# A change to a kernel

A Trainium2 kernel in Tile for eight cores. Each change is traced through the code before it is run; then its result is given, and at the end why.

## The inputs

From the reference program:

~~~python
kernel_name = 'mk_adj_preln_d2_adj_512_76e627'
~~~

The reference program's inputs, by name, type and shape, before any split over the cores:

~~~text
x: bfloat16 [4096, 512]
adj: bfloat16 [4096, 4096]
L0_gnn_W: bfloat16 [512, 512]
L1_gnn_weight: bfloat16 [512, 512]
L1_gnn_bias: bfloat16 [512]
L1_gnn_node_w: bfloat16 [512, 1]
L1_gnn_edge_w: bfloat16 [512, 512]
~~~

## The kernel

This version passes the check below.

~~~python
import contextlib
from concourse import bass, mybir, masks
from concourse.replica_groups import get_cc_xor_peer_info
AF = mybir.ActivationFunctionType
OP = mybir.AluOpType
AX = mybir.AxisListType
BF = mybir.dt.bfloat16
F32 = mybir.dt.float32
NB = 4
CLIP = 0.99999988079071044921875
ZMAX = 8.31776618957519531250
LNSET = "natural_log_exp_and_others"
def input_shard_spec():
    c = ("core_a", "core_b", "hbm")
    return {"x": (c, None), "adj": (c, None)}
def kernel(tc, ins, outs):
    nc = tc.nc
    x, adj, out = ins["x"], ins["adj"], outs[0]
    with (
        tc.sbuf_pool(name="st", bufs=1) as st,
        tc.sbuf_pool(name="wk", bufs=1) as wk,
        tc.sbuf_pool(name="ov", bufs=1) as ov,
        tc.psum_pool(name="ps", bufs=1) as ps,
    ):
        xs = st.tile([128, NB, 512], BF, name="xs")
        w0 = ov.tile([128, 4, 512], BF, name="w0", offset=20480)
        we = ov.tile([128, 4, 512], BF, name="we", offset=65792)
        w1 = ov.tile([128, 4, 512], BF, name="w1", offset=69888)
        nw = st.tile([128, 512], BF, name="nw")
        bi = st.tile([128, 512], BF, name="bi")
        ab = [st.tile([128, 8, NB, 128], BF, name="ab%d" % b) for b in range(NB)]
        idb = st.tile([128, 128], BF, name="idb")
        idf = st.tile([128, 128], F32, name="idf")
        onf = st.tile([128, 128], F32, name="onf")
        cst = st.tile([128, 2], F32, name="cst")
        heA = [st.tile([128, 8, 512], BF, name="heA%d" % b) for b in range(NB)]
        supA = [st.tile([128, 8, 514], BF, name="supA%d" % b) for b in range(NB)]
        at = [ov.tile([128, 32, 128], BF, name="at%d" % b, offset=b * 8192) for b in range(NB)]
        xA = [ov.tile([128, 8, 516], BF, name="xA%d" % k, offset=32768 + k * 8256) for k in range(NB)]
        wu = ov.tile([128, 512], BF, name="wu", offset=0)
        nc.vector.memset(wu[:], 1.0)
        for k in range(NB):
            nc.sync.dma_start(out=xs[:, k, :], in_=x[k * 128:(k + 1) * 128, :])
            if k == 1:
                nc.sync.dma_start(out=w0[:], in_=ins["L0_gnn_W"].rearrange("(k p) d -> p k d", p=128))
        def behind(dma, ins_):
            if ins_ is not None:
                tc.add_manual_dep(dma.ins, ins_.ins.name, mybir.DependencyInfo(mybir.DependencyClass.Sync, mybir.DependencyReason.DATA), reason="queue order")
        def load_adj(b, after=None):
            behind(nc.sync.dma_start(out=ab[b][:].rearrange("p r k c -> p (r k c)"), in_=adj[b * 128:(b + 1) * 128, :]), after)
        def load_rest(after):
            behind(nc.sync.dma_start(out=we[:], in_=ins["L1_gnn_edge_w"].rearrange("(k p) d -> p k d", p=128)), after)
            behind(nc.sync.dma_start(out=w1[:], in_=ins["L1_gnn_weight"].rearrange("(k p) d -> p k d", p=128)), after)
            behind(nc.sync.dma_start(out=nw[:], in_=ins["L1_gnn_node_w"][:, :].rearrange("d o -> o d").broadcast_to([128, 512])), after)
            behind(nc.sync.dma_start(out=bi[:], in_=ins["L1_gnn_bias"][:].unsqueeze(0).broadcast_to([128, 512])), after)
        load_adj(0)
        load_adj(1)
        masks.make_identity(nc, idb[:])
        masks.make_identity(nc, idf[:])
        nc.vector.memset(onf[:], 1.0)
        nc.vector.memset(cst[:, 0:1], 1e-5)
        nc.vector.memset(cst[:, 1:2], 1.0)
        eps, one = cst[:, 0:1], cst[:, 1:2]
        nc.scalar.preload_act_table_set(LNSET)
        def small(name, n=1, bufs=2):
            return wk.tile([128, n], F32, name=name, tag=name, bufs=bufs)
        def tr_ps(name):
            return ps.tile([128, 1024], BF, name=name, tag="tr", bufs=2)
        def acc_ps(name):
            return ps.tile([128, 512], F32, name=name, tag="acc", bufs=4)
        def mm_ps(name):
            return ps.tile([128, 512], F32, name=name, tag="mm", bufs=2)
        shared = [t[:] for t in (*xA, *heA, *supA)]
        ET = mybir.EngineType
        with contextlib.ExitStack() as stk:
            stk.enter_context(tc.manual_schedule(engines={ET.PE, ET.DVE, ET.Activation, ET.Pool}))
            ccs = stk.enter_context(contextlib.ExitStack())
            cc = ccs.enter_context(tc.collective(replica_groups=[list(range(8))], shared_outs=shared, sems=12))
            sx, sh, ss = (cc.sems[4 * i:4 * i + 4] for i in range(3))
            def gather(dst, src, sem, pat="R p f -> S p R f"):
                n = cc.remote_dma_broadcast_einops(dst, src, remote_sem=sem, repeat=pat)
                cc.wait_inc(sem, n, acquire=[dst])
            mv = small("mv", 2 * NB, 1)
            hh = small("hh", NB, 1)
            qq = small("qq", NB, 1)
            h0 = {}
            t0s = {}
            mxp = {}
            hs = []
            def warm(n):
                wp = ps.tile([128, 512], F32, name="wp", tag="mm", bufs=2)
                for i in range(n):
                    nc.tensor.matmul(wp[:], wu[:, 0:128], wu[:], start=True, stop=True)
            warm(7)
            def stat(k):
                s6 = small("s6", 6)
                nc.vector.bn_stats(s6[:], xs[:, k, :])
                nc.vector.bn_aggr(mv[:, 2 * k:2 * k + 2], s6[:])
            def relu0(k):
                h = wk.tile([128, 512], BF, name="h", tag="h", bufs=3)
                nc.vector.tensor_scalar(h[:], xs[:, k, :], mv[:, 2 * k:2 * k + 1], 0.0, op0=OP.subtract, op1=OP.max)
                tp = tr_ps("tpx")
                for d in range(4):
                    nc.tensor.transpose(tp[:, d * 128:(d + 1) * 128], h[:, d * 128:(d + 1) * 128], idb[:])
                h0[k], t0s[k] = h, tp
            def sqh(k):
                jk2 = wk.tile([128, 512], BF, name="jk2", tag="jk2", bufs=1)
                nc.scalar.activation(jk2[:], h0[k][:], AF.Square, accum_out=hh[:, k:k + 1])
            def mxk(k):
                hT = wk.tile([128, 512], BF, name="hT", tag="hT", bufs=2)
                nc.vector.tensor_copy(hT[:], t0s[k][:, 0:512])
                mp = acc_ps("mxp") if k < 2 else mm_ps("mxp")
                for d in range(4):
                    nc.tensor.matmul(mp[:], hT[:, d * 128:(d + 1) * 128], w0[:, d, :], start=d == 0, stop=d == 3)
                mxp[k] = mp
            def sqm(k):
                jk2 = wk.tile([128, 512], BF, name="jk2", tag="jk2", bufs=1)
                nc.scalar.activation(jk2[:], mxp[k][:], AF.Square, accum_out=qq[:, k:k + 1])
            sent = {}
            def scal(p):
                ks = slice(2 * p, 2 * p + 2)
                vv = mv[:].rearrange("p (k t) -> p k t", t=2)[:, ks, 1]
                lnv = small("lnv", 2)
                nc.scalar.activation(lnv[:], vv, AF.Ln, bias=eps)
                r2 = small("r2", 2)
                nc.scalar.activation(r2[:], lnv[:], AF.Exp, scale=-1.0)
                yield
                xn2 = small("xn2", 2)
                nc.vector.tensor_mul(xn2[:], hh[:, ks], r2[:])
                nc.vector.tensor_scalar_max(xn2[:], xn2[:], 1e-20)
                yield
                lx = small("lx", 2)
                nc.scalar.activation(lx[:], xn2[:], AF.Ln)
                cx = small("cx", 2)
                nc.scalar.activation(cx[:], lx[:], AF.Exp, scale=0.5)
                yield
                nc.vector.tensor_scalar_min(cx[:], cx[:], CLIP)
                yield
                l1 = small("l1", 2)
                l2 = small("l2", 2)
                nc.scalar.activation(l1[:], cx[:], AF.Ln, bias=one)
                nc.scalar.activation(l2[:], cx[:], AF.Ln, bias=one, scale=-1.0)
                yield
                mn2 = small("mn2", 2)
                nz = small("nz", 2)
                nc.vector.tensor_mul(mn2[:], qq[:, ks], r2[:])
                nc.vector.tensor_scalar_max(mn2[:], mn2[:], 1e-20)
                nc.vector.tensor_scalar(nz[:], mn2[:], 1e-20, 0.5, op0=OP.is_gt, op1=OP.mult)
                lm = small("lm", 2)
                nc.scalar.activation(lm[:], mn2[:], AF.Ln)
                yield
                ar = small("ar", 4)
                nc.vector.tensor_sub(ar[:, 0:2], l1[:], l2[:])
                nc.vector.tensor_sub(ar[:, 2:4], l2[:], l1[:])
                dl = small("dl", 4)
                nc.vector.tensor_sub(dl[:, 0:2], lm[:], lx[:])
                nc.vector.scalar_tensor_tensor(dl[:, 2:4], lm[:], -1.0, lnv[:], op0=OP.mult, op1=OP.subtract)
                yield
                rr = small("rr", 4)
                nc.scalar.activation(rr[:], dl[:], AF.Exp, scale=0.5)
                yield
                ag = small("ag", 4)
                nc.vector.tensor_mul(ag[:, 0:2], rr[:, 0:2], ar[:, 0:2])
                nc.vector.tensor_mul(ag[:, 2:4], rr[:, 0:2], ar[:, 2:4])
                nc.vector.tensor_mul(nz[:], nz[:], rr[:, 2:4])
                ee = small("ee", 4)
                nc.scalar.activation(ee[:], ag[:], AF.Exp)
                yield
                cf = small("cf", 2)
                gm = small("gm", 2)
                nc.vector.tensor_sub(cf[:], ee[:, 0:2], ee[:, 2:4])
                nc.vector.tensor_add(gm[:], ee[:, 0:2], ee[:, 2:4])
                nc.vector.tensor_mul(cf[:], cf[:], nz[:])
                nc.vector.tensor_scalar(gm[:], gm[:], 0.5, 1e-15 - 1.0, op0=OP.mult, op1=OP.max)
                sks = []
                for j in range(2):
                    sk = ov.tile([128, 520], BF, name="xsend%d" % (2 * p + j), offset=24576 + (2 * p + j) * 1056)
                    nc.gpsimd.memset(sk[:, 258:260], 1.0)
                    nc.vector.tensor_copy(sk[:, 256:257], gm[:, j:j + 1])
                    sks.append(sk)
                for j in range(2):
                    nc.vector.tensor_sub(sks[j][:, 257:258], gm[:, j:j + 1], sks[j][:, 256:257])
                for j in range(2):
                    k = 2 * p + j
                    d = sks[j][:].rearrange("p (s c) -> p s c", s=2)[:, :, 0:256]
                    m = mxp[k][:].rearrange("p (s c) -> p s c", s=2)
                    if j == 0:
                        sent[k] = nc.scalar.mul(d, m, cf[:, j:j + 1])
                    else:
                        sent[k] = nc.vector.tensor_scalar_mul(d, m, cf[:, j:j + 1])
                for j in range(2):
                    gather(xA[2 * p + j][:], sks[j][:, 0:516], sx[2 * p + j])
                yield
            def trp(b, k, tag="tr"):
                tp = ps.tile([128, 1024], BF, name="tpa", tag=tag, bufs=4 if tag == "acc" else 2)
                for r in range(8):
                    nc.tensor.transpose(tp[:, r * 128:(r + 1) * 128], ab[b][:, r, k, :], idb[:])
                return at[b][:, k * 8:(k + 1) * 8, :].rearrange("p r c -> p (r c)"), tp
            def trans(b, ks=range(NB), eng=None, tag="tr"):
                for k in ks:
                    tp = ps.tile([128, 1024], BF, name="tpa", tag=tag, bufs=2)
                    for r in range(8):
                        nc.tensor.transpose(tp[:, r * 128:(r + 1) * 128], ab[b][:, r, k, :], idb[:])
                    dst = at[b][:, k * 8:(k + 1) * 8, :].rearrange("p r c -> p (r c)")
                    if (k % 2 if eng is None else eng):
                        nc.scalar.copy(dst, tp[:])
                    else:
                        nc.vector.tensor_copy(dst, tp[:])
            def step(g, n=1):
                for _ in range(n):
                    while next(g, 1) == 0:
                        pass
            def both(ga, na, gb, nb):
                while na > 0 or nb > 0:
                    if na > 0:
                        na -= next(ga, 99) != 0
                    if nb > 0:
                        nb -= next(gb, 99) != 0
            stat(0)
            relu0(0)
            sqh(0)
            warm(1)
            stat(1)
            relu0(1)
            sqh(1)
            mxk(0)
            g = scal(0)
            step(g)
            mxk(1)
            sqm(0)
            step(g)
            stat(2)
            step(g)
            step(g)
            sqm(1)
            relu0(2)
            step(g)
            e1 = trp(0, 1, "acc")
            step(g)
            step(g)
            mxk(2)
            e2 = trp(0, 2, "acc")
            step(g)
            step(g)
            step(g, 99)
            load_adj(2, sent[1])
            def blocks(dst, src):
                for p in range(4):
                    for a in range(4):
                        (nc.sync if (p + a) % 2 else nc.gpsimd).dma_start(out=dst[32 * a:32 * a + 32, p * 1024:(p + 1) * 1024], in_=src[32 * p:32 * p + 32, a * 1024:(a + 1) * 1024])
            def turn(dst, src, t0):
                return nc.vector.transpose(dst[:].rearrange("p (a i t) -> p t a i", a=4, t=32)[:, t0:t0 + 8], src.rearrange("p (t a j) -> p t a j", t=8, a=4))
            a5 = {}
            def transd(b, a, t0, t1):
                if a + t0 == 0:
                    a5[b] = ov.tile([128, 4096], BF, name="a5_%d" % b, offset=73984 + 8192 * (b - 2))
                i = nc.vector.transpose(
                    a5[b][:].rearrange("p (a i t) -> p a t i", a=4, t=32)[:, a, t0:t1],
                    ab[b][:].rearrange("p r k (a j) -> p a (r k) j", a=4)[:, a, t0:t1])
                if t1 == 32:
                    for p in range(4):
                        (nc.sync if p % 2 else nc.gpsimd).dma_start(out=at[b][32 * a:32 * a + 32, p * 8:(p + 1) * 8, :].rearrange("j t c -> j (t c)"), in_=a5[b][32 * p:32 * p + 32, a * 1024:(a + 1) * 1024])
                return i
            accs = {}
            def aggr(b, k, rr=range(8)):
                if k == 0:
                    accs[b] = tuple(ps.tile([128, 512], F32, name=n, tag="tr" if b == 2 else "acc", bufs=2 if b == 2 else 4) for n in ("accL", "accR"))
                aL, aR = accs[b]
                for r in rr:
                    lw = at[b][:, k * 8 + r, :] if b < 2 else at[b][:].rearrange("p t c -> p (t c)").rearrange("p (c t) -> p t c", t=32)[:, r * 4 + k]
                    s, e = k + r == 0, k * 8 + r == 31
                    nc.tensor.matmul(aL[:, 0:259], lw, xA[k][:, r, 0:259], start=s, stop=e)
                    nc.tensor.matmul(aR[:, 0:256], lw, xA[k][:, r, 260:516], start=s, stop=e)
            def evac(e, eng=None):
                (eng or nc.vector.tensor_copy)(e[0], e[1][:])
            e0 = trp(0, 0)
            e3 = trp(0, 3, "acc")
            f1 = trp(1, 1, "acc")
            sqh(2)
            sqm(2)
            evac(e0, nc.scalar.copy)
            stat(3)
            relu0(3)
            f0 = trp(1, 0)
            g = scal(1)
            step(g)
            sqh(3)
            mxk(3)
            evac(f1, nc.scalar.copy)
            evac(e2)
            evac(e1)
            step(g)
            step(g)
            step(g)
            evac(f0)
            evac(e3)
            step(g)
            sqm(3)
            aggr(0, 0)
            step(g)
            aggr(1, 0)
            step(g, 99)
            nsc = [small("nsc%d" % b, 1, 1) for b in range(NB)]
            x2, heS, supS = {}, {}, {}
            def latex(b):
                x2[b] = ov.tile([128, 512], F32, name="x2_%d" % b, offset=73984 + b * 2048)
            def late(b):
                heS[b] = ov.tile([128, 512], BF, name="heS%d" % b, offset=82176 + b * 1024)
                supS[b] = ov.tile([128, 514], BF, name="supS%d" % b, offset=86272 + b * 1056)
            hts = {}
            def mida(b):
                aL, aR = accs[b]
                rs = wk.tile([128, 512], F32, name="rs", tag="rs", bufs=2)
                jk2 = wk.tile([128, 512], BF, name="jk2", tag="jk2", bufs=1)
                n2 = small("n2", 2)
                nc.scalar.activation(jk2[:, 0:256], aL[:, 0:256], AF.Square, accum_out=n2[:, 0:1])
                yield 0
                nc.scalar.activation(jk2[:, 256:512], aR[:, 0:256], AF.Square, accum_out=n2[:, 1:2])
                yield 0
                da = small("da", 3)
                pos = small("pos")
                sg = small("sg")
                rd = small("rd")
                rd2 = small("rd2")
                ha = small("ha")
                nc.vector.tensor_copy(da[:, 1:3], aL[:, 257:259])
                yield 0
                nc.vector.tensor_add(da[:, 0:1], aL[:, 256:257], da[:, 1:2])
                yield 0
                nc.vector.tensor_scalar(ha[:], da[:, 2:3], 0.0, 2.0, op0=OP.is_ge, op1=OP.mult)
                yield 0
                nc.vector.tensor_scalar(pos[:], da[:, 0:1], 0.0, 2.0, op0=OP.is_ge, op1=OP.mult)
                yield 0
                nc.vector.tensor_scalar_add(ha[:], ha[:], -1.0)
                yield 0
                nc.vector.tensor_scalar_add(pos[:], pos[:], -1.0)
                yield 0
                nc.vector.tensor_mul(sg[:], pos[:], ha[:])
                yield 0
                nc.vector.tensor_scalar(rd[:], da[:, 0:1], pos[:], 1e-10, op0=OP.mult, op1=OP.max)
                yield 0
                nc.vector.tensor_scalar(ha[:], da[:, 2:3], ha[:], 0.5, op0=OP.mult, op1=OP.mult)
                yield 0
                nc.vector.reciprocal(rd[:], rd[:])
                yield 0
                nc.scalar.activation(rs[:, 0:256], aL[:, 0:256], AF.Relu, scale=sg[:])
                yield 0
                nc.vector.tensor_scalar(rs[:, 256:512], aR[:, 0:256], sg[:], 0.0, op0=OP.mult, op1=OP.max)
                yield 0
                nc.vector.scalar_tensor_tensor(rd2[:], rd[:], -1.0, rd[:], op0=OP.mult, op1=OP.mult)
                yield 0
                yield 1
                pp = small("pp")
                q2 = small("q2", 2)
                sqr = small("sqr")
                nc.vector.tensor_scalar(sqr[:], n2[:, 0:1], n2[:, 1:2], rd2[:], op0=OP.add, op1=OP.mult)
                yield 0
                nc.vector.tensor_scalar(q2[:, 0:1], sqr[:], 1.0, 1e-10, op0=OP.add, op1=OP.max)
                yield 0
                nc.vector.tensor_scalar(q2[:, 1:2], sqr[:], -1.0, 1e-37, op0=OP.mult, op1=OP.max)
                yield 0
                yield 1
                lq = small("lq", 2)
                nc.scalar.activation(lq[:], q2[:], AF.Ln)
                yield 0
                sq = small("sq", 2)
                nc.scalar.activation(sq[:], lq[:], AF.Exp, scale=0.5)
                yield 0
                jk3 = wk.tile([128, 512], BF, name="jk2", tag="jk2", bufs=1)
                nc.scalar.activation(jk3[:], rs[:], AF.Square, accum_out=pp[:])
                yield 0
                yield 1
                f = small("f")
                nc.vector.tensor_scalar_add(f[:], sq[:, 0:1], 1.0)
                yield 0
                nc.vector.reciprocal(f[:], f[:])
                yield 0
                na = small("na")
                nc.vector.tensor_scalar(na[:], f[:], sq[:, 1:2], 1e-10, op0=OP.mult, op1=OP.max)
                yield 0
                c = small("c")
                nc.vector.tensor_scalar_min(c[:], na[:], CLIP)
                yield 0
                nc.vector.reciprocal(na[:], na[:])
                yield 0
                t1 = small("t1")
                nc.vector.tensor_scalar(t1[:], f[:], rd[:], na[:], op0=OP.mult, op1=OP.mult)
                yield 0
                yield 1
                la = small("la")
                lb = small("lb")
                nc.scalar.activation(la[:], c[:], AF.Ln, bias=one)
                yield 0
                nc.scalar.activation(lb[:], c[:], AF.Ln, bias=one, scale=-1.0)
                yield 0
                nc.vector.tensor_scalar_max(pp[:], pp[:], 1e-37)
                yield 0
                rp = small("rp")
                nc.scalar.activation(rp[:], pp[:], AF.Ln)
                yield 0
                nc.scalar.activation(rp[:], rp[:], AF.Exp, scale=0.5)
                yield 0
                yield 1
                z = small("z")
                nc.vector.tensor_scalar(z[:], la[:], lb[:], ha[:], op0=OP.subtract, op1=OP.mult)
                yield 0
                kz = small("kz", 2)
                nc.vector.tensor_scalar(kz[:, 0:1], z[:], ZMAX, t1[:], op0=OP.min, op1=OP.mult)
                yield 0
                un = small("un")
                nc.vector.tensor_scalar(un[:], kz[:, 0:1], rp[:], 1e-10, op0=OP.mult, op1=OP.max)
                yield 0
                nc.vector.tensor_scalar_mul(kz[:, 1:2], kz[:, 0:1], -1.0)
                yield 0
                yield 1
                ev = small("ev")
                nc.scalar.activation(ev[:], un[:], AF.Exp, scale=-2.0)
                yield 0
                yield 1
                dn = small("dn")
                nc.vector.scalar_tensor_tensor(dn[:], ev[:], 1.0, un[:], op0=OP.add, op1=OP.mult)
                yield 0
                nu = small("nu")
                nc.vector.tensor_scalar(nu[:], ev[:], kz[:, 1:2], kz[:, 0:1], op0=OP.mult, op1=OP.add)
                yield 0
                nc.vector.reciprocal(dn[:], dn[:])
                yield 0
                nc.vector.tensor_mul(nu[:], nu[:], dn[:])
                yield 0
                yield 1
                nc.vector.scalar_tensor_tensor(x2[b][:], rs[:], nu[:], xs[:, b, :], op0=OP.mult, op1=OP.add)
                yield 0
                s6 = small("s6", 6)
                nc.vector.bn_stats(s6[:], x2[b][:])
                yield 0
                m2 = small("m2", 2)
                nc.vector.bn_aggr(m2[:], s6[:])
                yield 0
                yield 1
                lv = small("lv")
                nc.scalar.activation(lv[:], m2[:, 1:2], AF.Ln, bias=eps)
                yield 0
                rsd = small("rsd")
                nc.scalar.activation(rsd[:], lv[:], AF.Exp, scale=-0.5)
                yield 0
                yield 1
                nmr = small("nmr")
                nc.vector.scalar_tensor_tensor(nmr[:], m2[:, 0:1], -1.0, rsd[:], op0=OP.mult, op1=OP.mult)
                yield 0
                h = wk.tile([128, 512], BF, name="h", tag="h", bufs=3)
                nc.scalar.activation(h[:], x2[b][:], AF.Relu, bias=nmr[:], scale=rsd[:])
                yield 0
                nc.gpsimd.tensor_tensor(x2[b][:], x2[b][:], bi[:], op=OP.add)
                yield 0
                hs.append(h)
            tps = {}
            def midt(b):
                tp = ps.tile([128, 1024], BF, name="tph", tag="mm", bufs=2)
                for d in range(4):
                    nc.tensor.transpose(tp[:, d * 128:(d + 1) * 128], hs[b][:, d * 128:(d + 1) * 128], idb[:])
                tps["t", b] = tp
            def midtc(b):
                hT = wk.tile([128, 512], BF, name="hT", tag="hT", bufs=2)
                nc.scalar.copy(hT[:], tps["t", b][:, 0:512])
                hts[b] = hT
            def midb(b):
                hT = hts[b]
                hp = mm_ps("hp")
                for m in range(4):
                    for d in range(4):
                        nc.tensor.matmul(hp[:, m * 128:(m + 1) * 128], we[:, d, m * 128:(m + 1) * 128], hT[:, d * 128:(d + 1) * 128], start=d == 0, stop=d == 3)
                tps["b", b] = hp
            def midbc(b):
                nc.scalar.copy(heS[b][:], tps["b", b][:])
                gather(heA[b][:], heS[b][:], sh[b])
            prs = {}
            def nodew(b):
                pr = ov.tile([128, 512], F32, name="pr", tag="pr", bufs=2, offset=55296)
                nc.gpsimd.tensor_tensor(pr[:], hs[b][:], nw[:], op=OP.mult)
                prs[b] = pr
            def nodes(b):
                nc.gpsimd.tensor_copy(supS[b][:, 512:513], nsc[b][:])
                nc.gpsimd.tensor_tensor(supS[b][:, 513:514], nsc[b][:], supS[b][:, 512:513], op=OP.subtract)
            def midc(b):
                hT = hts[b]
                sp = mm_ps("sp")
                for d in range(4):
                    nc.tensor.matmul(sp[:], hT[:, d * 128:(d + 1) * 128], w1[:, d, :], start=d == 0, stop=d == 3)
                tps["c", b] = sp
            def midcc(b):
                nc.scalar.copy(supS[b][:, 0:512], tps["c", b][:])
            def midcn(b):
                for c in {2: [], 3: [2, 3]}.get(b, [b]):
                    jk = wk.tile([128, 512], BF, name="jk", tag="jk", bufs=1)
                    nc.scalar.activation(jk[:], prs[c][:], AF.Identity, accum_out=nsc[c][:])
                if b == NB - 1:
                    nodes(2)
                    gather(supA[2][:], supS[2][:], ss[2])
                if b != 2:
                    nodes(b)
                    gather(supA[b][:], supS[b][:], ss[b])
            es = {}
            cm = [small("cm%d" % b, 8, 1) for b in range(NB)]
            mks = {}
            def mask(b, k):
                mk = ov.tile([128, 8, 128], BF, name="mk", tag="mk", bufs=3, offset=49152)
                nc.vector.tensor_scalar(mk[:], ab[b][:, :, k, :], 0.0, -9e15, op0=OP.is_le, op1=OP.mult)
                mks[b, k] = mk
            epo = {}
            def edgep(b, k):
                if (b, k) not in mks:
                    mask(b, k)
                es[b, k] = ov.tile([128, 1024], F32, name="es%d_%d" % (b, k), offset=(b % 3) * 16384 + k * 4096)
                for f in range(2):
                    ep = ps.tile([128, 512], F32, name="ep", tag="tr" if b == 1 and k < 2 else "acc", bufs=2 if b == 1 and k < 2 else 4)
                    for m in range(4):
                        nc.tensor.matmul(ep[:], heS[b][:, m * 128:(m + 1) * 128], heA[k][:, 4 * f:4 * f + 4, m * 128:(m + 1) * 128], start=m == 0, stop=m == 3)
                    epo[b, k, f] = ep
            def edged(b, k, g=None, n=2):
                for f in range(2):
                    nc.vector.tensor_tensor_reduce(
                        es[b, k][:, f * 512:(f + 1) * 512], epo[b, k, f][:], mks[b, k][:, 4 * f:4 * f + 4, :].rearrange("p r c -> p (r c)"),
                        1.0, -3e38, OP.add, OP.max, accum_out=cm[b][:, 2 * k + f:2 * k + f + 1])
                    if g is not None:
                        step(g, n)
            def edge(b, k, g=None, n=2):
                edgep(b, k)
                edged(b, k, g, n)
            natt = []
            def node():
                sa = small("sa", 32, 1)
                for k in range(NB):
                    nc.vector.tensor_add(sa[:, k * 8:(k + 1) * 8], supA[k][:, :, 512], supA[k][:, :, 513])
                m1 = small("m1", 1, 1)
                nc.vector.tensor_reduce(m1[:], sa[:], axis=AX.X, op=OP.max)
                yield
                tpm = mm_ps("tpm")
                nc.tensor.transpose(tpm[0:1, 0:128], m1[:], idf[:])
                g1 = small("g1", 1, 1)
                nc.vector.tensor_reduce(g1[0:1, :], tpm[0:1, 0:128], axis=AX.X, op=OP.max, negate=True)
                yield
                bp = mm_ps("bp")
                nc.tensor.matmul(bp[:, 0:1], onf[0:1, :], g1[0:1, :], start=True, stop=True)
                ng = small("ng", 1, 1)
                nc.vector.tensor_copy(ng[:], bp[:, 0:1])
                se = small("se", 1, 1)
                nc.scalar.activation(sa[:], sa[:], AF.Exp, bias=ng[:], accum_out=se[:])
                for b in range(NB):
                    a = small("natt%d" % b, 1, 1)
                    nc.scalar.activation(a[:], nsc[b][:], AF.Exp, bias=ng[:])
                    natt.append(a)
                yield
                tb = mm_ps("tb")
                nc.tensor.matmul(tb[:, 0:1], onf[:], se[:], start=True, stop=True)
                rt = small("rt", 1, 1)
                nc.vector.reciprocal(rt[:], tb[:, 0:1])
                for b in range(NB):
                    nc.vector.tensor_mul(natt[b][:], natt[b][:], rt[:])
                yield
            pvs = {}
            dss = {}
            nms = {}
            pts = {}
            ebs = {}
            ebf = {}
            def negmax(b):
                if b not in nms:
                    nms[b] = small("nm", 1, 4)
                    nc.vector.tensor_reduce(nms[b][:], cm[b][:], axis=AX.X, op=OP.max, negate=True)
                    dss[b] = small("ds", 4, 4)
            def expo(b, k):
                negmax(b)
                n = 4 * b + k
                if b == 3 and k < 3:
                    eb = ov.tile([128, 8, 128], BF, name="eb3", tag="eb3", bufs=3, offset=49152)
                elif b == 3 or n % 9 < 5:
                    eb = ov.tile([128, 8, 128], BF, name="eb", tag="eb", bufs=5, offset=55296)
                elif n % 9 < 7:
                    eb = wk.tile([128, 8, 128], BF, name="ebr", tag="rs", bufs=2)
                else:
                    eb = xs[:].rearrange("p k (r c) -> p (k r) c", c=128)[:, 8 * (n % 9 - 7):8 * (n % 9 - 6), :]
                nc.scalar.activation(eb[:].rearrange("p r c -> p (r c)") if n % 9 < 7 or b == 3 else xs[:].rearrange("p k c -> p (k c)")[:, 1024 * (n % 9 - 7):1024 * (n % 9 - 6)], es[b, k][:], AF.Exp, bias=nms[b][:], accum_out=dss[b][:, k:k + 1])
                ebs[b, k] = eb
                ebf[b, k] = eb[:].rearrange("p r c -> p (r c)") if n % 9 < 7 or b == 3 else xs[:].rearrange("p k c -> p (k c)")[:, 1024 * (n % 9 - 7):1024 * (n % 9 - 6)]
            def mula(b, k):
                eb = ebs[b, k]
                (nc.gpsimd if b < 2 else nc.vector).tensor_tensor(eb[:], eb[:], ab[b][:, :, k, :], op=OP.mult)
            def tran(b, k):
                eb = ebs[b, k]
                tp = tr_ps("tpp")
                for r in range(8):
                    nc.tensor.transpose(tp[:, r * 128:(r + 1) * 128], eb[:, r, :], idb[:])
                pt = ov.tile([128, 1024], BF, name="pt", tag="pt", bufs=4, offset=65792)
                if k % 2:
                    nc.vector.tensor_copy(pt[:], tp[:])
                else:
                    nc.scalar.copy(pt[:], tp[:])
                pts[b, k] = pt
            p5, p6 = {}, {}
            def trand(b, k):
                if k == 0:
                    p5[b] = ov.tile([128, 4096], BF, name="p5_%d" % b, offset=16384 if b == 2 else 82176)
                    p6[b] = ov.tile([128, 4096], BF, name="p6_%d" % b, offset=24576 if b == 2 else 32768)
                turn(p5[b], ebf[b, k], 8 * k)
                if k == NB - 1:
                    blocks(p6[b], p5[b])
            dens = {}
            obs = []
            def fin(b, c0, c1, pv):
                n = c1 - c0
                ob = ov.tile([128, n], BF, name="ob%d" % len(obs), offset=40960 + 1024 * len(obs))
                nc.vector.scalar_tensor_tensor(ob[:], pv[:, 0:n], dens[b][:], x2[b][:, c0:c1], op0=OP.mult, op1=OP.add)
                dst = heA[b][:].rearrange("p r c -> p (r c)")[:, 8 * c0:8 * c1].rearrange("p (r c) -> p r c", r=8)
                obs.append((ob, dst, out.rearrange("(r k p) d -> k p r d", p=128, k=NB)[b][:, :, c0:c1]))
            def pvm(b, k, c0=0, c1=512):
                if k == 0:
                    pvs[b] = mm_ps("pv")
                pv = pvs[b]
                for r in range(8):
                    lw = pts[b, k][:, r * 128:(r + 1) * 128] if b < 2 else p6[b][:].rearrange("p (c t) -> p t c", t=32)[:, k * 8 + r]
                    nc.tensor.matmul(pv[:, 0:c1 - c0], lw, supA[k][:, r, c0:c1], start=k + r == 0, stop=k * 8 + r == 31)
                if k == NB - 1:
                    if c0 == 0:
                        den = small("den", 1, 4)
                        nc.vector.tensor_reduce(den[:], dss[b][:], axis=AX.X, op=OP.add)
                        nc.vector.reciprocal(den[:], den[:])
                        nc.vector.tensor_mul(den[:], den[:], natt[b][:])
                        dens[b] = den
                    fin(b, c0, c1, pv)
            def run(*gs):
                live = list(gs)
                while live:
                    live = [q for q in live if next(q, live) is not live]
            trans(1, (2,), 1)
            aggr(0, 1)
            transd(2, 0, 0, 32)
            trans(1, (3,), 0)
            aggr(1, 1)
            for q in range(1, 4):
                last = transd(2, q, 0, 32)
            aggr(0, 2)
            aggr(0, 3)
            for b in range(NB):
                latex(b)
                late(b)
            g0 = mida(0)
            pieces = iter([(a, t) for a in range(4) for t in (0, 16)])
            def piece(n):
                for _ in range(n):
                    a, t = next(pieces)
                    transd(3, a, t, t + 16)
            load_adj(3, last)
            step(g0, 3)
            load_rest(last)
            aggr(1, 2)
            aggr(1, 3)
            step(g0, 1)
            piece(4)
            step(g0, 1)
            piece(4)
            g1 = mida(1)
            step(g0, 2)
            next(g1)
            next(g1)
            step(g0, 1)
            both(g0, 1, g1, 1)
            step(g0, 1)
            step(g1, 2)
            step(g0, 99)
            step(g1, 2)
            for k in range(NB):
                aggr(2, k)
            g2 = mida(2)
            aggr(3, 0)
            aggr(3, 1)
            midt(0)
            midtc(0)
            step(g1, 1)
            next(g2)
            next(g2)
            step(g1, 3)
            aggr(3, 2, range(4))
            midb(0)
            aggr(3, 2, range(4, 8))
            midbc(0)
            nodew(0)
            step(g1, 99)
            step(g2, 2)
            aggr(3, 3)
            mask(0, 0)
            midc(0)
            midt(1)
            midtc(1)
            midcc(0)
            step(g2, 4)
            midb(1)
            midbc(1)
            nodew(1)
            step(g2, 99)
            midcn(0)
            nodew(2)
            mask(1, 0)
            mask(0, 1)
            g3 = mida(3)
            next(g3)
            next(g3)
            edgep(0, 0)
            midc(1)
            edgep(1, 0)
            midt(2)
            midtc(2)
            step(g3, 2)
            edged(0, 0)
            step(g3, 2)
            midcc(1)
            midcn(1)
            edged(1, 0)
            midb(2)
            midbc(2)
            step(g3, 2)
            edge(0, 1, g3, 3)
            step(g3, 99)
            nodew(3)
            edge(1, 1)
            midc(2)
            midcc(2)
            midcn(2)
            edge(2, 0)
            edge(2, 1)
            midt(3)
            midtc(3)
            edge(0, 2)
            midb(3)
            midbc(3)
            midc(3)
            midcc(3)
            midcn(3)
            steps = [(b, k) for b in range(NB) for k in range(NB)]
            edge(1, 2)
            edge(2, 2)
            edge(0, 3)
            expo(0, 0)
            mula(0, 0)
            edge(1, 3)
            for k in range(1, 4):
                expo(0, k)
                mula(0, k)
            gn = node()
            step(gn)
            expo(1, 0)
            mula(1, 0)
            edge(2, 3)
            step(gn)
            expo(1, 1)
            mula(1, 1)
            edge(3, 0)
            step(gn)
            expo(1, 2)
            mula(1, 2)
            edge(3, 1)
            step(gn)
            expo(1, 3)
            mula(1, 3)
            expo(2, 0)
            tran(0, 0)
            edge(3, 2)
            mula(2, 0)
            trand(2, 0)
            tran(0, 1)
            edge(3, 3)
            negmax(3)
            expo(2, 1)
            ccs.close()
            cc2 = stk.enter_context(tc.collective(replica_groups=[list(range(8))], shared_outs=[t[:] for t in heA], sems=6))
            so = cc2.sems
            for n in range(12):
                if n == 0:
                    expo(2, 2)
                    expo(2, 3)
                elif n < 5:
                    expo(3, n - 1)
                if n < 6:
                    tran(*steps[n + 2])
                if n < 7:
                    mula(*steps[n + 9])
                    trand(*steps[n + 9])
                pvm(*steps[n], 0, 512 if n < 8 else 256)
            for b, c0 in ((2, 256), (3, 0), (3, 256)):
                for k in range(NB):
                    pvm(b, k, c0, c0 + 256)
            def peer(core, arm):
                return get_cc_xor_peer_info(core, core % 8, node_id_4=arm.node_id_4)
            for arm in tc.SwitchCoreId([ET.Pool, ET.SP]):
                me = arm.logical % 8
                to = peer(arm.logical, arm)
                for i, (ob, dst, rows) in enumerate(obs):
                    cc2.remote_dma(dst[:, me, :], ob[:], remote_sem=so[i], pid=to.peer_pid, routing_id=to.peer_routing_id, dma_engine_mask=to.peer_dma_mask)
                if me == 0:
                    total = sum(bin(peer(arm.logical + r, arm).peer_dma_mask).count("1") for r in range(8))
                    for i, (ob, dst, rows) in enumerate(obs):
                        cc2.wait_inc(so[i], total, acquire=[dst])
                        nc.sync.dma_start(out=rows, in_=dst)
~~~

## The check

Each version is built for the chip and then run in the instruction-level simulator with its race detector on. The run must end, and the outputs must be finite and agree with the reference within bounds. A version can fail by a data race, a semaphore race, a deadlock, NaN or inf, wrong values, a read of memory that it has not written, or a refusal by the build. The simulator fills memory that was never written with NaN and refuses most reads of bytes that still belong to an earlier tile. Tile gives a tile its slot at its first write; tiles of one tag take their slots in the order in which the code first writes them, while other ready work may be reordered; a deadlock over slots is found when the kernel is built.

## Change 1, to the kernel above

~~~diff
--- before.py
+++ after.py
@@ -86,7 +86,7 @@
             h0 = {}
             t0s = {}
             mxp = {}
-            hs = []
+            hs = {}
             def warm(n):
                 wp = ps.tile([128, 512], F32, name="wp", tag="mm", bufs=2)
                 for i in range(n):
@@ -210,6 +210,9 @@
                 for _ in range(n):
                     while next(g, 1) == 0:
                         pass
+            def op(g):
+                if next(g, 2) == 1:
+                    next(g, 2)
             def both(ga, na, gb, nb):
                 while na > 0 or nb > 0:
                     if na > 0:
@@ -452,7 +455,7 @@
                 yield 0
                 nc.gpsimd.tensor_tensor(x2[b][:], x2[b][:], bi[:], op=OP.add)
                 yield 0
-                hs.append(h)
+                hs[b] = h
             tps = {}
             def midt(b):
                 tp = ps.tile([128, 1024], BF, name="tph", tag="mm", bufs=2)
@@ -472,6 +475,7 @@
                 tps["b", b] = hp
             def midbc(b):
                 nc.scalar.copy(heS[b][:], tps["b", b][:])
+            def midbg(b):
                 gather(heA[b][:], heS[b][:], sh[b])
             prs = {}
             def nodew(b):
@@ -523,6 +527,17 @@
                         1.0, -3e38, OP.add, OP.max, accum_out=cm[b][:, 2 * k + f:2 * k + f + 1])
                     if g is not None:
                         step(g, n)
+            def edgeph(b, k, f, tag):
+                if f == 0:
+                    es[b, k] = ov.tile([128, 1024], F32, name="es%d_%d" % (b, k), offset=(b % 3) * 16384 + k * 4096)
+                ep = ps.tile([128, 512], F32, name="ep", tag=tag, bufs=2 if tag == "tr" else 4)
+                for m in range(4):
+                    nc.tensor.matmul(ep[:], heS[b][:, m * 128:(m + 1) * 128], heA[k][:, 4 * f:4 * f + 4, m * 128:(m + 1) * 128], start=m == 0, stop=m == 3)
+                epo[b, k, f] = ep
+            def edgedh(b, k, f):
+                nc.vector.tensor_tensor_reduce(
+                    es[b, k][:, f * 512:(f + 1) * 512], epo[b, k, f][:], mks[b, k][:, 4 * f:4 * f + 4, :].rearrange("p r c -> p (r c)"),
+                    1.0, -3e38, OP.add, OP.max, accum_out=cm[b][:, 2 * k + f:2 * k + f + 1])
             def edge(b, k, g=None, n=2):
                 edgep(b, k)
                 edged(b, k, g, n)
@@ -643,101 +658,308 @@
             for b in range(NB):
                 latex(b)
                 late(b)
-            g0 = mida(0)
             pieces = iter([(a, t) for a in range(4) for t in (0, 16)])
             def piece(n):
                 for _ in range(n):
                     a, t = next(pieces)
                     transd(3, a, t, t + 16)
+            aggr(1, 2)
             load_adj(3, last)
-            step(g0, 3)
             load_rest(last)
-            aggr(1, 2)
+            g0 = mida(0)
+            op(g0)
+            op(g0)
+            op(g0)
+            op(g0)
+            op(g0)
+            op(g0)
+            op(g0)
+            op(g0)
+            op(g0)
+            op(g0)
+            op(g0)
+            op(g0)
+            op(g0)
+            op(g0)
+            op(g0)
+            op(g0)
+            op(g0)
+            op(g0)
             aggr(1, 3)
-            step(g0, 1)
-            piece(4)
-            step(g0, 1)
-            piece(4)
+            op(g0)
+            op(g0)
+            op(g0)
+            op(g0)
+            op(g0)
+            op(g0)
+            op(g0)
+            op(g0)
+            op(g0)
+            op(g0)
+            op(g0)
+            op(g0)
+            op(g0)
+            op(g0)
+            op(g0)
+            op(g0)
+            op(g0)
+            aggr(2, 0)
+            op(g0)
             g1 = mida(1)
-            step(g0, 2)
-            next(g1)
-            next(g1)
-            step(g0, 1)
-            both(g0, 1, g1, 1)
-            step(g0, 1)
-            step(g1, 2)
+            op(g1)
+            piece(1)
+            op(g1)
+            op(g0)
+            op(g1)
+            piece(1)
+            op(g1)
+            piece(1)
+            aggr(2, 1)
+            op(g1)
+            piece(1)
+            op(g1)
+            piece(1)
+            op(g1)
+            piece(1)
+            aggr(2, 2)
+            op(g1)
+            piece(1)
+            op(g1)
+            piece(1)
+            op(g1)
+            op(g0)
+            op(g0)
+            op(g0)
+            op(g1)
+            op(g1)
+            op(g1)
+            aggr(2, 3)
+            op(g0)
+            op(g1)
+            op(g1)
+            op(g0)
+            op(g1)
+            op(g0)
+            op(g1)
+            op(g0)
+            op(g1)
+            op(g0)
+            g2 = mida(2)
+            op(g2)
+            aggr(3, 0)
+            op(g1)
+            op(g1)
+            op(g1)
+            op(g1)
+            op(g1)
+            op(g1)
+            op(g0)
+            op(g1)
+            op(g1)
+            op(g2)
+            op(g2)
+            op(g1)
+            op(g2)
+            op(g1)
+            op(g2)
+            op(g0)
+            op(g2)
+            op(g1)
+            op(g2)
+            op(g2)
             step(g0, 99)
-            step(g1, 2)
-            for k in range(NB):
-                aggr(2, k)
-            g2 = mida(2)
-            aggr(3, 0)
+            op(g1)
+            op(g2)
+            op(g2)
             aggr(3, 1)
+            op(g2)
+            op(g2)
+            op(g1)
+            op(g1)
+            op(g1)
+            op(g1)
+            op(g2)
+            op(g2)
+            op(g1)
+            op(g1)
+            op(g2)
+            op(g1)
+            op(g2)
+            op(g1)
+            op(g1)
+            op(g1)
+            op(g2)
+            op(g2)
+            op(g1)
             midt(0)
+            op(g1)
+            op(g2)
+            op(g2)
+            op(g2)
+            aggr(3, 2)
+            op(g2)
+            op(g1)
             midtc(0)
-            step(g1, 1)
-            next(g2)
-            next(g2)
-            step(g1, 3)
-            aggr(3, 2, range(4))
+            op(g2)
+            op(g1)
+            op(g2)
+            op(g1)
+            op(g2)
+            op(g2)
+            op(g1)
+            op(g2)
+            op(g2)
+            op(g1)
+            op(g2)
+            op(g2)
+            step(g1, 99)
             midb(0)
-            aggr(3, 2, range(4, 8))
+            mask(0, 0)
+            mask(1, 0)
+            op(g2)
+            op(g2)
+            op(g2)
+            midt(1)
+            mask(0, 1)
             midbc(0)
+            aggr(3, 3)
+            op(g2)
+            op(g2)
+            op(g2)
+            midtc(1)
+            midbg(0)
+            op(g2)
+            op(g2)
+            op(g2)
+            op(g2)
+            op(g2)
+            op(g2)
+            midb(1)
             nodew(0)
-            step(g1, 99)
-            step(g2, 2)
-            aggr(3, 3)
-            mask(0, 0)
+            g3 = mida(3)
+            op(g3)
+            op(g2)
+            op(g3)
+            op(g3)
+            op(g2)
+            op(g3)
             midc(0)
-            midt(1)
-            midtc(1)
+            op(g3)
+            op(g3)
+            op(g2)
+            op(g3)
+            nodew(1)
+            op(g3)
+            midbc(1)
+            op(g3)
+            op(g3)
+            op(g3)
+            op(g3)
+            op(g2)
+            op(g3)
+            op(g3)
+            midc(1)
+            op(g2)
+            op(g3)
             midcc(0)
-            step(g2, 4)
-            midb(1)
-            midbc(1)
-            nodew(1)
+            midbg(1)
+            op(g3)
+            op(g3)
+            op(g3)
             step(g2, 99)
+            edgeph(1, 0, 0, 'acc')
+            midcc(1)
+            midcn(1)
+            midt(2)
+            edgedh(1, 0, 0)
+            edgeph(1, 0, 1, 'acc')
             midcn(0)
             nodew(2)
-            mask(1, 0)
-            mask(0, 1)
-            g3 = mida(3)
-            next(g3)
-            next(g3)
-            edgep(0, 0)
-            midc(1)
-            edgep(1, 0)
-            midt(2)
+            op(g3)
+            op(g3)
+            op(g3)
+            edgeph(0, 0, 0, 'tr')
+            op(g3)
+            op(g3)
+            edgedh(1, 0, 1)
             midtc(2)
-            step(g3, 2)
-            edged(0, 0)
-            step(g3, 2)
-            midcc(1)
-            midcn(1)
-            edged(1, 0)
+            op(g3)
+            op(g3)
+            edgeph(0, 1, 0, 'tr')
+            op(g3)
+            op(g3)
+            op(g3)
+            edgedh(0, 0, 0)
+            op(g3)
+            op(g3)
+            midc(2)
+            op(g3)
+            edgedh(0, 1, 0)
+            op(g3)
+            op(g3)
+            op(g3)
+            edgeph(0, 0, 1, 'acc')
+            op(g3)
+            midcc(2)
+            op(g3)
+            op(g3)
+            op(g3)
+            op(g3)
             midb(2)
+            op(g3)
+            edgedh(0, 0, 1)
+            op(g3)
+            op(g3)
+            edgeph(0, 1, 1, 'acc')
             midbc(2)
-            step(g3, 2)
-            edge(0, 1, g3, 3)
+            mask(1, 1)
+            mask(2, 0)
+            midbg(2)
+            edgeph(2, 0, 0, 'acc')
+            op(g3)
+            edgedh(0, 1, 1)
+            edgeph(2, 0, 1, 'acc')
+            edgedh(2, 0, 0)
+            mask(2, 1)
+            edgeph(2, 1, 0, 'tr')
+            edgedh(2, 0, 1)
+            op(g3)
+            edgeph(2, 1, 1, 'tr')
+            op(g3)
+            edgedh(2, 1, 0)
+            op(g3)
+            op(g3)
             step(g3, 99)
+            edgeph(1, 1, 0, 'acc')
+            edgedh(2, 1, 1)
+            midt(3)
+            edgedh(1, 1, 0)
+            edgeph(1, 1, 1, 'acc')
+            midtc(3)
             nodew(3)
-            edge(1, 1)
-            midc(2)
-            midcc(2)
-            midcn(2)
-            edge(2, 0)
-            edge(2, 1)
-            midt(3)
-            midtc(3)
-            edge(0, 2)
             midb(3)
+            edgedh(1, 1, 1)
+            mask(0, 2)
+            midc(3)
             midbc(3)
-            midc(3)
+            mask(1, 2)
+            mask(2, 2)
+            midbg(3)
+            edgeph(1, 2, 0, 'acc')
             midcc(3)
             midcn(3)
+            edgeph(0, 2, 0, 'acc')
+            edgedh(1, 2, 0)
+            edgeph(0, 2, 1, 'tr')
+            edgedh(0, 2, 0)
+            edgeph(1, 2, 1, 'tr')
+            edgedh(0, 2, 1)
+            edgeph(2, 2, 0, 'acc')
+            edgedh(1, 2, 1)
+            edgeph(2, 2, 1, 'acc')
+            edgedh(2, 2, 0)
+            edgedh(2, 2, 1)
             steps = [(b, k) for b in range(NB) for k in range(NB)]
-            edge(1, 2)
-            edge(2, 2)
             edge(0, 3)
             expo(0, 0)
             mula(0, 0)
~~~

### Trace

1. Hunks in order.
 - `hs = {}` and `hs[b] = h`: a list becomes a dictionary.
 - `op(g)`: one `next`, plus a second if the first gave 1.
 - `midbc` is split: `midbg` now does the `gather` on `sh[b]`.
 - `edgeph`/`edgedh`: half of `edgep`/`edged`, with an explicit PSUM tag (`tr` or `acc`).
 - Main body: `mida(0..3)`, `aggr`, `piece`, `mask`, `nodew`, `mid*` and edges are interleaved anew. This touches tags `acc`, `tr`, `mm`, `rs`, `jk`, `jk2`, `h`, `hT`, `pr`, `mk`, the `small` tags, and the overlays at 0..90368.

2. `hs[b]`. Is it set before use? `hs[b] = h` runs after the last `yield 0`, so the generator must be exhausted. `step(g0, 99)` precedes `midt(0)`, `step(g1, 99)` precedes `midt(1)`, `step(g2, 99)` precedes `midt(2)`, and `step(g3, 99)` precedes `midt(3)`. `nodew(b)` also follows in each case. Closed.

3. `midbg`. Each `midbg(b)` follows `midbc(b)`, which writes `heS[b]`. It also precedes the first edge that reads `heA[b]`: `midbg(0)` before `edgeph(1, 0, 0)`, `midbg(1)` before `edgeph(0, 1, 0)`, `midbg(2)` before `edgeph(1, 2, 0)`. Each gather keeps its own semaphore. Closed.

4. Overlays.
 - `mk` has three slots at 49152..55296. These bytes lie in `xA[1]` (41024..49280) and `xA[2]` (49280..57536). The three masks now stand before `aggr(3, 3)`, but after `aggr(3, 1)` and `aggr(3, 2)`, the last readers of those two tiles.
 - `pr` at 55296..59392 also covers `xA[3]` from 57536, but `nodew(0)` stands after `aggr(3, 3)`.
 - `heS[0]` at 82176 covers `a5_3`. `piece(1)` is called 1+2 times before `aggr(2, 1)`, 3 before `aggr(2, 2)` and 2 after it, which is 8. The iterator has 8 entries, all issued before `midbc(0)`.
 - `es(1,0)` at 16384 covers `at2`, last read by `aggr(2, 3)`.
 Closed.

5. PSUM tags. `aggr(2, 0)` takes both `tr` slots, and the earlier `tr` tiles have been evacuated. `aggr(3, 0)` needs the two slots of `accs[0]`, whose reads are among the first 14 operations of `g0`; those precede it. The first `acc` edges take slots whose `g1` reads are past. The `tr` edges follow the `g2` reads. By `midc(1)`, `g3` has done 14 operations, so its `aL`/`aR` reads are issued before `edgeph(0, 0, 1, 'acc')`. No cycle here.

6. The `mida` generator, numbered by operation:
 - 1 and 2: the two Squares into `jk2[:, 0:256]` and `jk2[:, 256:512]`;
 - 3 to 12: `da` through the reciprocal of `rd`;
 - 13 and 14: `rs`;
 - 15: `rd2`;
 - 16 to 18: `sqr` and both halves of `q2`;
 - 19: `lq`; 20: `sq`;
 - 21: `jk3 = wk.tile([128, 512], BF, name="jk2", tag="jk2", bufs=1)` with a Square into it;
 - 22 onward: the rest, ending at 49.
 `op` skips each `yield 1`, so one call is exactly one operation.

7. Tags with two buffers: can `g2` need a slot that `g0` still holds? At `g2 = mida(2)`, `g0` is at about operation 45. `n2` of `g0` was last read at 16, `da` at 11 and `ha` at 33. `rs` of `g2` is first written at its operation 13, after `step(g0, 99)`. `g3` begins after `step(g1, 99)`. No cycle from these tags.

8. Tag `jk2` has a single buffer, and one `mida` writes the same tile in operations 1 and 2. Does another tile of the tag fall between them?
 - For `g0`, the two calls are adjacent.
 - For `g1`, only `piece(1)` stands between them, on DVE and DMA.
 - For `g2`, count the `op(g1)` calls before it. Two stand around the first `piece`, then one after `op(g0)` (3) and one more (4). Three come between `aggr(2, 1)` and `aggr(2, 2)` (7). Three follow (10), then a run of three (13). After `aggr(2, 3)` come two (15), then 16, 17 and 18, alternating with `op(g0)`.
 So `g1` has done operation 18 when `g2 = mida(2)` and its first `op(g2)` run.

9. What follows the first `op(g2)`: `aggr(3, 0)`, then six `op(g1)`, which are operations 19 to 24 of `g1`. Then `op(g0)`, two more `op(g1)` (25 and 26), and only then the second `op(g2)`. Operation 21 of `g1` is in this window.
 On ScalarE the issue order is therefore:
 - `g2` op 1: first write of `g2`'s `jk2` tile, which takes the only slot;
 - `g1` op 19 and op 20;
 - `g1` op 21: first write of a new `jk2` tile;
 - `g2` op 2: `nc.scalar.activation(jk2[:, 256:512], aR[:, 0:256], ...)`, on the tile still holding the slot.

10. Can op 21 get a slot? The tag has `bufs=1`. The slot is released only after every access of `g2`'s tile, op 2 included. Op 2 stands behind op 21 on the same engine.
 The Activation engine is in `tc.manual_schedule(engines={ET.PE, ET.DVE, ET.Activation, ET.Pool})`, so the scheduler keeps that written order. The Trainium skill's PSUM page also gives ScalarE's queue as strict FIFO. Op 21 waits for a release that needs op 2, and op 2 waits behind op 21. That is a closed cycle.
 The former text ran `next(g2)` twice in a row, so no tile came between the two halves.

11. Could the count be off enough to escape? Op 21 falls between the halves if `g1` stands anywhere from 13 to 20 when `g2` starts. It stands at 18, and eight `op(g1)` follow before the second `op(g2)`, so there is margin.

12. The same question for `g3`: between its first two operations only one `op(g2)` stands, and `g2` is by then well past operation 21. It closes there. `sqh` and `sqm` are each a single write and come earlier.

13. Remaining tags. `hT(2)` comes after `midb(0)` and `midc(0)`. `pr(2)` follows `midcn(0)` and `pr(3)` follows `midcn(1)`. `h` of `g3` needs `hs[0]` free, and `midt(0)` and `nodew(0)` are earlier. Nothing else is found.

14. Weighing: the one fault is the single `jk2` slot, held across `g1`'s operation 21 in the fixed ScalarE order. It does not depend on timing and arises at build time, before any value is computed. The forecast is a deadlock over the tag's slot, found when the kernel is built.

Verdict before the run: it deadlocks (chance of passing: 5 in 100).

### Result

The version deadlocked.

~~~text
concourse.bass_interp.DeadlockException: Deadlock detected!
Tile jk2_855 (needed by I-856, InstActivation from kernel.py::373) is waiting for a slot of tag 'jk2' (without tag= or offset=, a tile's tag is its name) of pool 'wk' (bufs=1); all of that tag's slots are held by jk2_830.
If the tiles on a line above must be live at the same time, raise bufs= for their tag or give some of them another tag.
Core 0, ins I-863, InstActivation from kernel.py::447 deadlocked waiting for instruction I-856, InstActivation from kernel.py::373 to start in instruction I-863
Core 0, ins I-867, InstActivation from kernel.py::321 deadlocked waiting for instruction I-863, InstActivation from kernel.py::447 to start in instruction I-867
Core 0, ins I-880, InstActivation from kernel.py::395 deadlocked waiting for instruction I-867, InstActivation from kernel.py::321 to start in instruction I-880
Core 0, ins I-883, InstTensorScalarPtr from kernel.py::451 deadlocked waiting for instruction I-863, InstActivation from kernel.py::447 to complete in instruction I-883
Core 0, ins I-884, InstTensorScalarPtr from kernel.py::335 deadlocked waiting for instruction I-883, InstTensorScalarPtr from kernel.py::451 to start in instruction I-884
Core 0, ins I-885, InstActivation from kernel.py::397 deadlocked waiting for instruction I-880, InstActivation from kernel.py::395 to start in instruction I-885
Core 0, ins I-886, InstTensorScalarPtr from kernel.py::337 deadlocked waiting for instruction I-884, InstTensorScalarPtr from kernel.py::335 to start in instruction I-886
Core 0, ins I-887, InstTensorScalarPtr from kernel.py::339 deadlocked waiting for instruction I-884, InstTensorScalarPtr from kernel.py::335 to complete in instruction I-887
Core 0, ins I-887, InstTensorScalarPtr from kernel.py::339 deadlocked waiting for instruction I-886, InstTensorScalarPtr from kernel.py::337 to start in instruction I-887
Core 0, ins I-889, InstActivation from kernel.py::
~~~

## Trying a fix

Steps 8 to 10 found this. `jk2_855`, needed by I-856 (line 373), is operation 21 of `g1`; the holder `jk2_830` is `g2`'s. I-867 (line 321) is `g2`'s second Square, waiting through I-863. The last printed line is cut. The two Squares must be adjacent.

~~~diff
--- before.py
+++ after.py
@@ -746,5 +746,4 @@
             op(g0)
             g2 = mida(2)
-            op(g2)
             aggr(3, 0)
             op(g1)
@@ -757,4 +756,5 @@
             op(g1)
             op(g1)
+            op(g2)
             op(g2)
             op(g2)
~~~

Both Squares of `g2` now follow operation 26 of `g1`, so no `jk2` tile comes between them, and every later operation keeps its place. `g2` still stands at 8 when `g0` is drained, so the tags with two buffers gain no third holder. At `g3`'s first two operations `g2` is past 30. The masks, PSUM tags and overlays were recounted without a cycle. A second fault hidden behind the build failure remains possible. Chance of passing: 88 in 100.

The patched version passed the check.

The run confirms that with `g2`'s Squares together the kernel builds and passes; the patched version was not run on a chip. The patch cures the fault and gives up the early first Square of `g2`, before `aggr(3, 0)`. The cause overstates "must be adjacent": other operations may stand between them if none first-writes a `jk2` tile. The `yield 0` there stays fragile, but `g1` and `g3` meet no such tile.

## Why change 1 failed

The deciding rule comes from Tile's release rule: a slot is released only after all of its tile's accesses, so a tile written in two parts holds it across the `yield 0` between them. The kernel before the change ran each generator's two Squares with no other `jk2` write between, for `g2` as `next(g2)` twice in a row.

On a chip. The build stops while the instructions are being ordered, so no program exists and nothing reaches a chip.

The trace in hindsight. The forecast was right, and steps 8 to 10 are the deciding ones.

Step 9 is false in its list: "On ScalarE the issue order is therefore" leaves out `g0`'s operation 46, the `rsd` Exp, which stands between `g1`'s operation 21 and `g2`'s second half. The cycle is unaffected. Step 8 is also wrong that the `piece(1)` between `g1`'s halves is "on DVE and DMA": it is the first piece, with `t1` of 16, and `transd` issues its DMAs only when `t1 == 32`, so it is one DVE transpose. Step 1 ends the overlays at 90368, but `supS[3]` runs from 89440 to 90468. None of these touches the forecast.

The recounts hold: 49 operations, `g0` at 45, eight `piece` calls, eight `op(g1)` between the halves, and a window of 13 to 20. In the patched version `g1` stands at 26 before `g2`'s first Square, and the check passes.

To carry over. When generators that share a tag are interleaved more finely under a manual schedule, check whether tiles used on both sides of a `yield` still hold all of the tag's slots when another generator first writes a new tile of that tag. With `bufs=1` one such tile is enough. It is a deadlock if the uses that must come before a slot is released stand behind that first write, by the fixed order of an engine or through a dependency.
